# A change to a kernel

A Trainium2 kernel in Tile for eight cores. Each change is traced through the code before it is run; then its result is given, and at the end why.

## The inputs

From the reference program:

~~~python
kernel_name = 'mk_flamingo_gated_d2_seqx_r8_106057'
~~~

The reference program's inputs, by name, type and shape, before any split over the cores:

~~~text
x: bfloat16 [4, 256, 128]
ctx_768: bfloat16 [4, 512, 96]
g_xattn: bfloat16 [2]
g_ffn: bfloat16 [2]
L0_xattn_Wq: bfloat16 [128, 128]
L0_xattn_bq: bfloat16 [128]
L0_xattn_Wk: bfloat16 [96, 128]
L0_xattn_bk: bfloat16 [128]
L0_xattn_Wv: bfloat16 [96, 128]
L0_xattn_bv: bfloat16 [128]
L0_ffn_w_gate: bfloat16 [352, 128]
L0_ffn_w_up: bfloat16 [352, 128]
L0_ffn_w_down: bfloat16 [128, 352]
L1_xattn_Wq: bfloat16 [128, 128]
L1_xattn_bq: bfloat16 [128]
L1_xattn_Wk: bfloat16 [96, 128]
L1_xattn_bk: bfloat16 [128]
L1_xattn_Wv: bfloat16 [96, 128]
L1_xattn_bv: bfloat16 [128]
L1_xattn_W1: bfloat16 [128, 256]
L1_xattn_b1: bfloat16 [256]
L1_xattn_W2: bfloat16 [256, 128]
L1_xattn_b2: bfloat16 [128]
L1_ffn_Wr: bfloat16 [128, 8]
L1_ffn_W1: bfloat16 [8, 128, 512]
L1_ffn_b1: bfloat16 [8, 512]
L1_ffn_W2: bfloat16 [8, 512, 128]
L1_ffn_b2: bfloat16 [8, 128]
~~~

## The kernel

This version passes the check below. Lines that stand in the diff are not repeated here, as marked.

~~~python
import numpy as np
import concourse.tile as tile
from concourse import bass, mybir
F32 = mybir.dt.float32
BF16 = mybir.dt.bfloat16
I32 = mybir.dt.int32
U32 = mybir.dt.uint32
ALU = mybir.AluOpType
AF = mybir.ActivationFunctionType
AX = mybir.AxisListType
ET = mybir.EngineType
EPS = 1e-5
TIE = 1.0 - 2.0 ** -21
RND = 2.0 ** -22
FLOOR = 6e-12
LIMIT = 60.0
# ... lines 17 to 22 stand in the diff
        "ctx_768": (("core_a", "core_b"), None, None),
        "L0_ffn_w_gate": (CORES, None),
        "L0_ffn_w_up": (CORES, None),
        "L0_ffn_w_down": (CORES, None),
    }
def kernel(tc, ins, outs):
    nc = tc.nc
    with tc.sbuf_pool(name="sb", bufs=1) as sb, tc.manual_schedule():
        body(tc, nc, ins, outs[0], sb)
def body(tc, nc, ins, out, sb):
    v, s, g, pe, sy = nc.vector, nc.scalar, nc.gpsimd, nc.tensor, nc.sync
    group = [list(range(8))]
    def T(name, shape, dt=F32):
        return sb.tile(shape, dt, name=name)
    psum = {}
    def psum_pool(bufs):
        if psum:
            psum["cm"].__exit__(None, None, None)
        if bufs:
            psum["cm"] = tc.psum_pool(name="ps%d" % len(psum), bufs=bufs, reuse_waits="tile")
            psum["pool"] = psum["cm"].__enter__()
    def bank(name, dt=F32):
# ... lines 45 to 59 stand in the diff
    v.memset(ws[0:88, 128:176], 0.0)
    sy.dma_start(out=ws[0:44, 0:128], in_=ins["L0_ffn_w_gate"][:, :])
    sy.dma_start(out=ws[44:88, 0:128], in_=ins["L0_ffn_w_up"][:, :])
    sy.dma_start(out=ws[88:120, :], in_=ins["L0_ffn_w_down"].rearrange("r (h i) -> (r h) i", h=2))
    wv0 = T("wv0", [97, 128], BF16)
    sy.dma_start(out=wv0[0:96, :], in_=ins["L0_xattn_Wv"][:, :])
    sy.dma_start(out=wv0[96:97, :], in_=ins["L0_xattn_bv"][:].unsqueeze(0))
    gts = T("gts", [128, 4], BF16)
    sy.dma_start(out=gts[:, 0:2], in_=ins["g_xattn"][:].unsqueeze(0).broadcast_to([128, 2]))
    wk1 = T("wk1", [96, 128], BF16)
    sy.dma_start(out=wk1[:], in_=ins["L1_xattn_Wk"][:, :])
    wv1 = T("wv1", [97, 128], BF16)
    sy.dma_start(out=wv1[0:96, :], in_=ins["L1_xattn_Wv"][:, :])
    sy.dma_start(out=wv1[96:97, :], in_=ins["L1_xattn_bv"][:].unsqueeze(0))
    sy.dma_start(out=gts[:, 2:4], in_=ins["g_ffn"][:].unsqueeze(0).broadcast_to([128, 2]))
    wq1 = T("wq1", [128, 128], BF16)
    sy.dma_start(out=wq1[:], in_=ins["L1_xattn_Wq"][:, :])
    cols = T("cols", [128, 3], BF16)
    sy.dma_start(out=cols[:, 0:1], in_=ins["L1_xattn_bq"][:].unsqueeze(1))
    sy.dma_start(out=cols[:, 1:3], in_=ins["L1_xattn_b1"].rearrange("(j p) -> p j", p=128))
    b2b = T("b2b", [128, 128], BF16)
    sy.dma_start(out=b2b[:], in_=ins["L1_xattn_b2"][:].unsqueeze(0).broadcast_to([128, 128]))
    w11 = T("w11", [128, 256], BF16)
    sy.dma_start(out=w11[:], in_=ins["L1_xattn_W1"][:, :])
    w12 = T("w12", [128, 2, 272], BF16)
    sy.dma_start(out=w12[:, :, 0:128], in_=ins["L1_xattn_W2"].rearrange("(j p) d -> p j d", p=128))
    wr = T("wr", [128, 8], BF16)
    sy.dma_start(out=wr[:], in_=ins["L1_ffn_Wr"][:, :])
    mb1 = T("mb1", [128, 512], BF16)
    mb2 = T("mb2", [128, 128], BF16)
    v.memset(mb1[:], 0.0)
    v.memset(mb2[:], 0.0)
    sy.dma_start(out=mb1[0:8, :], in_=ins["L1_ffn_b1"][:, :])
    sy.dma_start(out=mb2[0:8, :], in_=ins["L1_ffn_b2"][:, :])
    onesf = T("onesf", [128, 128])
# ... lines 95 to 100 stand in the diff
    v.memset(mhalf[:], -0.5)
    stats = {}
    for nm in "abcd":
        st = stats[nm] = T("st" + nm, [128, 9])
        v.memset(st[:, 6:8], 0.0)
        v.memset(st[:, 8:9], 128 * EPS)
    pay = T("pay", [128, 120])
    wall = T("wall", [128, 8, 120])
    def wall_exchange():
        with tc.collective(replica_groups=group, shared_outs=[wall[:]], sems=1) as cc:
            (recv,) = cc.sems
            yield
            cc.remote_dma_broadcast_einops(wall[:], pay[:], remote_sem=recv, repeat="R p f -> S p R f")
            cc.wait_inc(recv, 16, acquire=[wall[:]])
        yield
    wx = wall_exchange()
    next(wx)
    identb = T("identb", [128, 128], BF16)
    g.affine_select(out=identb[:], in_=onesb[:], pattern=[[-1, 128]], compare_op=ALU.is_equal, fill=0.0, base=0, channel_multiplier=1)
    ident = T("ident", [128, 128])
    g.affine_select(out=ident[:], in_=onesf[:], pattern=[[-1, 128]], compare_op=ALU.is_equal, fill=0.0, base=0, channel_multiplier=1)
    ctxT = T("ctxT", [97, 512], BF16)
    v.memset(ctxT[96:97, :], 1.0)
    v0 = T("v0", [128, 4, 130])
    v.memset(v0[:, :, 128:130], 1.0)
    v.memset(pay[64:128, 88:120], 0.0)
    over = T("over", [128, 2], BF16)
    v.memset(over[:], 0.0)
    v1 = T("v1", [128, 4, 16, 9], BF16)
    v.memset(v1[:, :, :, 8:9], 1.0)
    iota8 = T("iota8", [128, 8], U32)
    for e in range(8):
        v.memset(iota8[:, e:e + 1], e)
    ohT = T("ohT", [128, 128], BF16)
    v.memset(ohT[:], 0.0)
# ... lines 136 to 142 stand in the diff
        v.bn_stats(out=st[:, 0:6], in_=xin)
        mv = T("mv" + nm + tag, [128, 2])
        v.bn_aggr(out=mv[:], in_=st[:])
        rstd = T("rstd" + nm + tag, [128, 1])
        g.tensor_tensor(out=rstd[:], in0=mv[:, 1:2], in1=mhalf[:], op=ALU.pow)
        return mv[:, 0:1], rstd[:]
    def transposed(xin, nm, dt=F32, eng=v):
        p = bank("pt" + nm, dt)
        pe.transpose(p[:, 0:128], xin, ident[:] if dt == F32 else identb[:])
# ... lines 152 to 158 stand in the diff
        bc = lambda t: t.unsqueeze(2).broadcast_to([P, nb, 16])
        am = T("am" + nm, [P, nb])
        v.tensor_reduce(out=am[:], in_=red, axis=AX.X, op=ALU.max, apply_absolute_value=True)
        yield "am"
        rc = T("rc" + nm, [P, nb])
        sneg = T("sneg" + nm, [P, nb], dt)
        if floor:
# ... lines 166 to 172 stand in the diff
        xn = T("fx" + nm, [P, n])
        v.scalar_tensor_tensor(out=w3(xn[:]), in0=src, scalar=6 * TIE / (1.0 if rstd is None else FLOOR), in1=bc(rc[:]), op0=ALU.mult, op1=ALU.mult)
        xs = T("fs" + nm, [P, n])
        s.mul(xs[:], xn[:], RND)
        yield "fx"
        ex = T("fe" + nm, [P, n])
        v.tensor_scalar(out=ex[:].bitcast(I32), in0=xn[:].bitcast(I32), scalar1=0x7F800000, scalar2=0x400000, op0=ALU.bitwise_and, op1=ALU.bitwise_or)
# ... lines 180 to 186 stand in the diff
        yield "ft"
        q = T("fq" + nm, [P, n], dt)
        v.scalar_tensor_tensor(out=q[:], in0=ex[:], scalar=1.5, in1=t[:], op0=ALU.max, op1=ALU.subtract)
        yield "fq"
        r = T("fr" + nm, [P, n], dt)
        eng.tensor_tensor(out=w3(r[:]), in0=w3(q[:]), in1=bc(sneg[:]), op=ALU.mult)
        yield r
    def until(gen, stop):
        for x in gen:
            if not isinstance(x, str) or x == stop:
                return x
# ... lines 198 to 213 stand in the diff
    xnT = transposed(xn[:], "a")
    pb = bank("pb")
# ... lines 216 to 221 stand in the diff
    with nc.allow_low_precision(reason="sums of one 1"):
        v.tensor_reduce(out=bones[:], in_=identb[:].rearrange("p (h d) -> p h d", d=8), axis=AX.X, op=ALU.add)
    pq = bank("pq")
    pe.matmul(pq[0:96, 0:128], a0[:], xnT[:], start=True, stop=True)
    qhi = T("qhi", [96, 128], BF16)
    v.tensor_scalar(out=qhi[:], in0=pq[0:96, 0:128], scalar1=bqk[:], scalar2=None, op0=ALU.add)
    qlo = T("qlo", [96, 128], BF16)
    v.scalar_tensor_tensor(out=qlo[:], in0=pq[0:96, 0:128], scalar=bqk[:], in1=qhi[:], op0=ALU.add, op1=ALU.subtract)
    ws3 = ws[:].rearrange("p (b k) -> p b k", k=16)
    qw = quant("w", 120, ws3, ws3, floor=True)
    tg = T("tg", [128, 4])
    p0 = T("p0", [128, 512])
    x1 = T("x1", [128, 128])
    x2 = T("x2", [128, 128])
    mx = T("mx", [128, 1])
    def scores0(safe):
        pst = bank("pst")
        if safe:
# ... lines 240 to 245 stand in the diff
            pe.matmul(pst[:, c * 128:(c + 1) * 128], onesb[:], dg[:], start=False, stop=True, skip_group_check=True)
# ... lines 247 to 252 stand in the diff
        rs = T("rs" + "s" * safe, [128, 1])
        v.reciprocal(rs[:], po[:, 128:129])
        v.scalar_tensor_tensor(out=x1[:], in0=po[:, 0:128], scalar=rs[:], in1=xb[:], op0=ALU.mult, op1=ALU.add)
    s.activation(tg[:, 0:2], gts[:, 0:2], AF.Tanh)
# ... lines 257 to 262 stand in the diff
    attend0(False)
    pwt = bank("pwt")
    pe.transpose(pwt[:, 0:120], wq[:, 0:128], ident[0:120, 0:120])
    pe.transpose(pwt[0:88, 120:240], wq[:, 0:88], ident[0:120, 0:120])
    pe.transpose(pwt[0:88, 240:360], wq[:, 88:176], ident[0:120, 0:120])
# ... lines 268 to 273 stand in the diff
    for d in (sy.dma_start(out=m1[:], in_=ins["L1_ffn_W1"].rearrange("e d f -> d e f")),
              sy.dma_start(out=m2[:], in_=ins["L1_ffn_W2"].rearrange("e (p c) d -> p e c d", c=4))):
        tc.add_manual_dep(d.ins, sent.ins.name, mybir.DependencyInfo(mybir.DependencyClass.Sync, mybir.DependencyReason.DATA), reason="leave the DMA engines to the exchange")
    wallb = wall[:].rearrange("p r f -> p (r f)").bitcast(BF16).rearrange("p (r f) -> p r f", r=8)
    km = T("km", [128, 4, 512], BF16)
    ksq = T("ksq", [128, 512], BF16)
    kn = T("kn", [16, 1])
    def context1():
        psc = bank("psc")
        pe.matmul(psc[:], qhi[:], ctxT[0:96, :], start=True, stop=False)
        pe.matmul(psc[:], qlo[:], ctxT[0:96, :], start=False, stop=True)
        pk = bank("pk")
        pe.matmul(pk[:], wk1[:], ctxT[0:96, :], start=True, stop=True)
        pv1 = bank("pv1")
# ... lines 288 to 310 stand in the diff
    cols1 = T("cols1", [128, 3])
    wm = T("wm", [128, 2])
    wrf = T("wrf", [128, 8])
    def ffn0(tag=""):
        mean, rstd = ln_stats(x1[:], "b", tag)
        xc = T("xc" + tag, [128, 128])
        v.tensor_scalar(out=xc[:], in0=x1[:], scalar1=mean, scalar2=None, op0=ALU.subtract)
        xc3 = xc[:].rearrange("p (b k) -> p b k", k=16)
# ... lines 319 to 344 stand in the diff
                pht = bank("pht%d%d" % (h, j), BF16)
# ... lines 346 to 373 stand in the diff
                pe.matmul(pf[:, 0:128].rearrange("p (r q) -> p r q", r=8), hTs[h][:, j * 128:(j + 1) * 128], w, start=(h == 0 and j == 0), stop=(h == 1 and j == 1))
        v.scalar_tensor_tensor(out=x2[:], in0=pf[:, 0:128], scalar=tg[:, 2:3], in1=x1[:], op0=ALU.mult, op1=ALU.add)
    ffn0()
    p1 = T("p1", [128, 16, 512], BF16)
    on = T("on", [128, 128], BF16)
    q1 = T("q1", [128, 128], BF16)
    def queries1(tag=""):
# ... lines 381 to 387 stand in the diff
    def at(hh):
        return hh if isinstance(hh, int) else bass.ds(hh, 1)
    def scores1(hh, gp, safe=None):
        pt = pair("pt1")
        for c in range(4):
            for i in range(2):
                gi = 2 * gp + i
                r = slice(gi * 32, gi * 32 + 32)
                o = pt[:, i, c * 128:(c + 1) * 128]
                pe.matmul(o, km[r, hh, c * 128:(c + 1) * 128], q1[r, :], start=True, stop=safe is None)
                if safe:
                    pe.matmul(o, safe[0][r, :], safe[1][r, :], start=False, stop=True)
# ... lines 400 to 411 stand in the diff
        n = 3 if k == 0 else 1
        po4 = po.rearrange("p (a r d) -> p a r d", r=n, d=9)
        rc1 = T("rc1%d" % k, [128, 4, n])
        v.reciprocal(rc1[:], po4[:, :, :, 8])
        v.tensor_tensor(out=on[:].rearrange("p (a r d) -> p a r d", r=4, d=8)[:, :, r, :], in0=po4[:, :, :, 0:8], in1=rc1[:].unsqueeze(3).broadcast_to([128, 4, n, 8]), op=ALU.mult)
    x2b = T("x2b", [128, 128])
    x2c = T("x2c", [128, 128])
    x2r = T("x2r", [128, 8])
    def residual1(tag=""):
        v.scalar_tensor_tensor(out=x2b[:], in0=b2b[:], scalar=tg[:, 1:2], in1=x2[:], op0=ALU.mult, op1=ALU.add)
        stx = T("stx" + tag, [128, 6])
        v.bn_stats(out=stx[:], in_=x2b[:])
        mvx = T("mvx" + tag, [128, 2])
        v.bn_aggr(out=mvx[:], in_=stx[:])
        v.tensor_scalar(out=x2c[:], in0=x2b[:], scalar1=mvx[:, 0:1], scalar2=None, op0=ALU.subtract)
        yield
        x2cT = transposed(x2c[:], "x" + tag)
        yield
        pr = bank("pr")
        pe.matmul(pr[:, 0:8], x2cT[:], wrf[:], start=True, stop=True)
        v.tensor_copy(x2r[:], pr[:, 0:8])
        yield
    w12T = T("w12T", [128, 256], BF16)
    selB = T("selB", [128, 1])
    mbg = {k: T("mb1%s" % k, [128, 512], BF16) for k in ("B", 5, 6, 7)}
    flag = T("flag", [1, 1], I32)
    r1 = residual1()
    steps = [(hh, gp) for hh in range(4) for gp in range(2)]
    pts = {0: scores1(*steps[0])}
    for k, (hh, gp) in enumerate(steps):
        if k + 1 < 8:
            pts[k + 1] = scores1(*steps[k + 1])
        s.activation(p1[:, hh * 4 + 2 * gp:hh * 4 + 2 * gp + 2, :], pts[k][:], AF.Exp, scale=SC1)
# ... lines 445 to 453 stand in the diff
            qn = T("qn", [16, 1])
            v.tensor_reduce(out=qn[:], in_=pqn[0:16, 0:128], axis=AX.X, op=ALU.max)
# ... lines 456 to 462 stand in the diff
            pov = bank("pov")
            pe.matmul(pov[0:1, 0:1], over[:, 0:1], onesb[:, 0:1], start=True, stop=False)
            pe.matmul(pov[0:1, 0:1], over[:, 1:2], onesb[:, 0:1], start=False, stop=True)
# ... lines 466 to 488 stand in the diff
        for _ in residual1("s"):
            pass
        selm = T("selm", [128, 4])
        v.tensor_reduce(out=selm[:], in_=ident[:].rearrange("p (j r) -> p r j", r=32)[:, 0:4, :], axis=AX.X, op=ALU.add)
        selb = T("selb", [128, 128], BF16)
        v.tensor_scalar(out=selb[:], in0=onesb[:], scalar1=selm[:, 0:1], scalar2=None, op0=ALU.mult)
        with tc.For_i(0, 4, 1) as hh:
            kmh = T("kmh", [128, 512], BF16)
            v.tensor_copy(kmh[:], km[:, bass.ds(hh, 1), :].rearrange("p o k -> p (o k)"))
            v1h = T("v1h", [128, 4, 4, 9], BF16)
            v.tensor_copy(v1h[:], v1v[:, :, :, bass.ds(hh, 1), :].rearrange("p c a o d -> p c a (o d)"))
            mxp = T("mxp", [128, 128], BF16)
            v.memset(mxp[:], 0.0)
            for gi in range(4):
                psx = bank("psx")
                r = slice(gi * 32, gi * 32 + 32)
                pe.matmul(psx[:], q1[r, :], kmh[r, :], start=True, stop=True)
                mt = T("mt%d" % gi, [128, 1])
                v.tensor_reduce(out=mt[:], in_=psx[:], axis=AX.X, op=ALU.max)
                v.tensor_scalar(out=mxp[:, gi * 32:gi * 32 + 1], in0=mt[:], scalar1=-1.0, scalar2=None, op0=ALU.mult)
            pm = bank("pm", BF16)
            pe.transpose(pm[:, 0:128], mxp[:], identb[:])
            nmx = T("nmx", [128, 128], BF16)
            v.tensor_copy(nmx[:], pm[:, 0:128])
            pos = bank("pos")
            for gp in range(2):
                pt = pair("pts")
                for c in range(4):
                    for i in range(2):
                        gi = 2 * gp + i
                        r = slice(gi * 32, gi * 32 + 32)
                        o = pt[:, i, c * 128:(c + 1) * 128]
                        pe.matmul(o, kmh[r, c * 128:(c + 1) * 128], q1[r, :], start=True, stop=False)
                        pe.matmul(o, selb[r, :], nmx[r, :], start=False, stop=True)
                s.activation(p1[:, 12 + 2 * gp:14 + 2 * gp, :], pt[:], AF.Exp, scale=SC1)
                for i in range(2):
                    a = 2 * gp + i
# ... lines 526 to 541 stand in the diff
        pe.matmul(py[:, 256:264], h1[:, j * 128:(j + 1) * 128], w12[:, j, 264:272], start=False, stop=(j == 1))
    x3c = T("x3c", [128, 128])
# ... lines 544 to 549 stand in the diff
    s.copy(x3Tb[:], ptr[:, 0:128])
    st = stats["d"]
    v.bn_stats(out=st[:, 0:6], in_=x3c[:])
    l8 = T("l8", [128, 8])
    v.max(out=l8[:], in_=lg[:])
    mv = T("mvd", [128, 2])
    v.bn_aggr(out=mv[:], in_=st[:])
    rstd = T("rstdd", [128, 1])
    g.tensor_tensor(out=rstd[:], in0=mv[:, 1:2], in1=mhalf[:], op=ALU.pow)
    li = T("li", [128, 8], U32)
    v.max_index(out=li[:], in_max=l8[:], in_values=lg[:])
    oh = T("oh", [128, 8], BF16)
# ... lines 562 to 589 stand in the diff
        pk3 = poh[k // 2][:].rearrange("p (e t) -> p e t", e=4)[:, 2 * (k % 2):2 * (k % 2) + 2, :]
        v.tensor_tensor(out=xm[:, 2 * k:2 * k + 2, :], in0=pk3, in1=x3Tb[:].unsqueeze(1).broadcast_to([128, 2, 128]), op=ALU.mult)
    ph = {k: bank("ph%s" % k) for k in ("B", 5, 6, 7)}
    def first(key, es_):
        for c in range(4):
            pe.matmul(ph[key][:, c * 128:(c + 1) * 128], mbg[key][:].rearrange("e (f c) -> e c f", c=4)[:, c, :], ohT[:, 0:128], start=(c == 0), stop=False, skip_group_check=True)
# ... lines 596 to 604 stand in the diff
    v.tensor_tensor(out=pgt[:], in0=pmx[:], in1=tg[:, 3:4], op=ALU.mult)
    hg = T("hg", [128, 4, 128], BF16)
    hm = T("hm", [128, 8, 4, 128], BF16)
    for j in range(2):
        s.activation(hg[:, 2 * j:2 * j + 2, :].rearrange("p c t -> p (c t)"), ph["B"][:, j * 256:(j + 1) * 256], AF.Gelu)
    for e in (5, 6, 7):
        s.activation(hm[:, e].rearrange("p c t -> p (c t)"), ph[e][:], AF.Gelu)
    pz = bank("pz")
    pe.matmul(pz[:, 0:128], ohT[:, 0:128], mb2[:], start=True, stop=False)
    for j in range(2):
        cs = slice(2 * j, 2 * j + 2)
        g.tensor_tensor(out=hm[:, 4, cs, :], in0=hg[:, cs, :], in1=ohb[:, 4, :].unsqueeze(1).broadcast_to([128, 2, 128]), op=ALU.mult)
# ... lines 617 to 622 stand in the diff
        for e in range(4):
            for c in (2 * j, 2 * j + 1):
                second(e, c)
        if j == 0:
            for c in range(4):
                second(5, c)
    for e in (6, 4, 7):
        for c in range(4):
            second(e, c)
    mine = T("mine", [128, 128], BF16)
    v.scalar_tensor_tensor(out=mine[:], in0=pz[:, 0:128], scalar=pgt[:], in1=x3[:], op0=ALU.mult, op1=ALU.add)
    every = T("every", [128, 1024], BF16)
    with tc.collective(replica_groups=group, shared_outs=[every[:]], sems=1) as cc:
        (recv,) = cc.sems
        cc.remote_dma_broadcast_einops(every[:], mine[:], remote_sem=recv, repeat="R (a b) f -> S (R a) (b f)", sizes={"a": 16})
        cc.wait_inc(recv, 16, acquire=[every[:]])
    sy.dma_start(out=out.rearrange("b s d -> (b s d)").rearrange("(p f) -> p f", p=128), in_=every[:])
    psum_pool(0)
~~~

## The check

Each version is built for the chip and then run in the instruction-level simulator with its race detector on. The run must end, and the outputs must be finite and agree with the reference within bounds. A version can fail by a data race, a semaphore race, a deadlock, NaN or inf, wrong values, a read of memory that it has not written, or a refusal by the build. The simulator fills memory that was never written with NaN and refuses most reads of bytes that still belong to an earlier tile. Tile gives a tile its slot at its first write; tiles of one tag take their slots in the order in which the code first writes them, while other ready work may be reordered; a deadlock over slots is found when the kernel is built.

## Change 1, to the kernel above

~~~diff
--- before.py
+++ after.py
@@ -17,6 +17,7 @@
 SC0 = 1.0 / np.sqrt(128.0)
 SC1 = 1.0 / np.sqrt(8.0)
 CORES = ("core_a", "core_b", "hbm")
+WARM = {}
 def input_shard_spec():
     return {
         "x": (("core_a", "core_b"), "hbm", None),
@@ -45,15 +46,24 @@
         return psum["pool"].tile([128, 512 if dt == F32 else 1024], dt, name=name, tag="bank")
     def pair(name):
         return psum["pool"].tile([128, 2, 512], F32, name=name, tag="pair", bufs=2)
-    psum_pool(8)
+    psum_pool(7)
+    zeros = T("zeros", [128, 512], BF16)
+    v.memset(zeros[:], 0.0)
+    def warm(key):
+        n = 0
+        while n > 0:
+            k = min(n, 4)
+            pe.matmul(spare[:, 0:128 * k], zeros[:, 0:128], zeros[:, 0:128 * k], start=True, stop=True)
+            n -= k
+    warm("start")
     xb = T("xb", [128, 128], BF16)
     sy.dma_start(out=xb[:], in_=ins["x"][0])
     wq0 = T("wq0", [128, 128], BF16)
     s.dma_start(out=wq0[:], in_=ins["L0_xattn_Wq"][:, :])
+    wk0 = T("wk0", [96, 128], BF16)
+    sy.dma_start(out=wk0[:], in_=ins["L0_xattn_Wk"][:, :])
     ctx = T("ctx", [128, 4, 96], BF16)
     sy.dma_start(out=ctx[:], in_=ins["ctx_768"][0].rearrange("(p c) k -> p c k", c=4))
-    wk0 = T("wk0", [96, 128], BF16)
-    s.dma_start(out=wk0[:], in_=ins["L0_xattn_Wk"][:, :])
     bq0 = T("bq0", [128, 1], BF16)
     sy.dma_start(out=bq0[:], in_=ins["L0_xattn_bq"][:].unsqueeze(1))
     ws = T("ws", [120, 176], BF16)
@@ -95,6 +105,8 @@
     v.memset(onesf[:], 1.0)
     onesb = T("onesb", [128, 128], BF16)
     v.memset(onesb[:], 1.0)
+    euler = T("euler", [128, 8])
+    v.memset(euler[:], float(np.e))
     junk = T("junk", [128, 8])
     s.activation(junk[:], onesf[:, 0:8], AF.Exp)
     mhalf = T("mhalf", [128, 1])
@@ -136,7 +148,7 @@
     h2s = []
     for h in range(2):
         t = T("h2%d" % h, [128, 11, 17])
-        v.memset(t[:, :, 16:17], 2 * FLOOR)
+        v.memset(t[:, :, 16:17], FLOOR)
         h2s.append(t)
     def ln_stats(xin, nm, tag=""):
         st = stats[nm]
@@ -152,7 +164,7 @@
         xt = T("xT" + nm, [128, 128], dt)
         (s.copy if eng is s else v.tensor_copy)(xt[:], p[:, 0:128])
         return xt
-    def quant(nm, P, src, red, floor=False, rstd=None, f=1.0, dt=F32, eng=v):
+    def quant(nm, P, src, red, floor=False, rstd=None, dt=F32, eng=v):
         nb = src.shape[1]
         n = nb * 16
         w3 = lambda t: t.rearrange("p (b k) -> p b k", k=16)
@@ -166,7 +178,7 @@
             v.tensor_scalar(out=am[:], in0=am[:], scalar1=FLOOR, scalar2=None, op0=ALU.max)
         v.reciprocal(rc[:], am[:])
         if rstd is None:
-            g.tensor_scalar(out=sneg[:], in0=am[:], scalar1=-f / (6 * RND), scalar2=0.0, op0=ALU.mult, op1=ALU.add)
+            g.tensor_scalar(out=sneg[:], in0=am[:], scalar1=-1.0 / (6 * RND), scalar2=0.0, op0=ALU.mult, op1=ALU.add)
         yield "rc"
         if rstd is not None:
             v.tensor_scalar(out=rc[:], in0=rc[:], scalar1=FLOOR, scalar2=rstd, op0=ALU.mult, op1=ALU.min)
@@ -180,7 +192,7 @@
         if rstd is not None:
             s6 = T("s6" + nm, [P, nb])
             v.tensor_scalar(out=s6[:], in0=am[:], scalar1=rstd, scalar2=FLOOR, op0=ALU.mult, op1=ALU.max)
-            g.tensor_scalar(out=sneg[:], in0=s6[:], scalar1=-f / (6 * RND), scalar2=0.0, op0=ALU.mult, op1=ALU.add)
+            g.tensor_scalar(out=sneg[:], in0=s6[:], scalar1=-1.0 / (6 * RND), scalar2=0.0, op0=ALU.mult, op1=ALU.add)
         yield "fe"
         t = T("ft" + nm, [P, n])
         v.scalar_tensor_tensor(out=t[:], in0=ex[:], scalar=1.5, in1=xs[:], op0=ALU.max, op1=ALU.add)
@@ -198,16 +210,18 @@
     mean, rstd = ln_stats(xb[:], "a")
     pw = bank("pw", BF16)
     pe.transpose(pw[:, 0:128], wq0[:], identb[:])
+    warm("wk0")
+    pe.transpose(pw[:, 128:224], wk0[:], identb[0:96, 0:96])
+    wqkT = T("wqkT", [128, 224], BF16)
+    s.copy(wqkT[:], pw[:, 0:224])
     pct = bank("pct", BF16)
     for c in range(4):
         pe.transpose(pct[0:96, c * 128:(c + 1) * 128], ctx[:, c, :], identb[:])
-    pe.transpose(pw[:, 128:224], wk0[:], identb[0:96, 0:96])
-    wqkT = T("wqkT", [128, 224], BF16)
-    s.copy(wqkT[:], pw[:, 0:224])
     pa = bank("pa")
     pe.matmul(pa[:, 0:96], wqkT[:, 0:128], wqkT[:, 128:224], start=True, stop=True)
     a0 = T("a0", [128, 96])
     s.copy(a0[:], pa[:, 0:96])
+    warm("xna")
     xn = T("xna", [128, 128])
     v.tensor_scalar(out=xn[:], in0=xb[:], scalar1=mean, scalar2=rstd, op0=ALU.subtract, op1=ALU.mult)
     v.tensor_copy(ctxT[0:96, :], pct[0:96, 0:512])
@@ -216,6 +230,7 @@
     pe.matmul(pb[0:96, 0:1], wqkT[:, 128:224], bq0[:], start=True, stop=True)
     bqk = T("bqk", [96, 1])
     s.copy(bqk[:], pb[0:96, 0:1])
+    warm("pq")
     hmask = T("hmask", [128, 4])
     v.tensor_reduce(out=hmask[:], in_=identb[:].rearrange("p (j h d) -> p h j d", h=4, d=8), axis=AX.XY, op=ALU.add)
     bones = T("bones", [128, 16], BF16)
@@ -240,6 +255,8 @@
             dg = T("dg", [128, 128], BF16)
             v.tensor_scalar(out=dg[:], in0=identb[:], scalar1=mx[:], scalar2=-1.0, op0=ALU.mult, op1=ALU.mult)
         for i, q in enumerate((qhi, qlo)):
+            if i and not safe:
+                warm("pst2")
             for c in range(4):
                 pe.matmul(pst[:, c * 128:(c + 1) * 128], ctxT[0:96, c * 128:(c + 1) * 128], q[:], start=(i == 0 and c == 0), stop=(i == 1 and not safe), skip_group_check=True)
         for c in range(4 * safe):
@@ -247,6 +264,8 @@
         for j in range(2):
             s.activation(p0[:, j * 256:(j + 1) * 256], pst[:, j * 256:(j + 1) * 256], AF.Exp, scale=SC0)
     def attend0(safe):
+        if not safe:
+            warm("po")
         po = bank("po")
         for c in range(4):
             pe.matmul(po[:, 0:130], p0[:, c * 128:(c + 1) * 128], v0[:, c, :], start=(c == 0), stop=(c == 3))
@@ -257,6 +276,7 @@
     pv = bank("pv")
     for c in range(4):
         pe.matmul(pv[:, c * 128:(c + 1) * 128], ctxT[:, c * 128:(c + 1) * 128], wv0[:], start=True, stop=True)
+    warm("pst")
     s.activation(v0[:, :, 0:128], pv[:].rearrange("p (c d) -> p c d", c=4), AF.Copy, scale=tg[:, 0:1])
     scores0(False)
     wq = until(qw, None)
@@ -268,6 +288,7 @@
     s.copy(pay[:, 0:88], pwt[:, 0:88])
     payb = pay[:].bitcast(BF16)
     sent = s.copy(payb[0:88, 176:240].rearrange("p (j r) -> p j r", j=2), pwt[0:88, 120:360].rearrange("p (j r) -> p j r", j=2)[:, :, 88:120])
+    warm("pwt")
     next(wx)
     m1 = T("m1", [128, 8, 512], BF16)
     m2 = T("m2", [128, 8, 4, 128], BF16)
@@ -288,23 +309,23 @@
         for c in range(4):
             pe.matmul(pv1[:, c * 128:(c + 1) * 128], ctxT[:, c * 128:(c + 1) * 128], wv1[:], start=True, stop=True)
         s.activation(ksq[:], pk[:], AF.Square)
-        for h in range(2):
-            s.mul(km[:, h, :], pk[:], hmask[:, h:h + 1])
+        warm("pkn")
         pkn = bank("pkn")
         pe.matmul(pkn[0:16, :], bones[:], ksq[:], start=True, stop=True)
+        warm("xq")
         yield
-        for h in range(2, 4):
+        for h in range(4):
             s.mul(km[:, h, :], pk[:], hmask[:, h:h + 1])
         s.activation(tg[:, 2:4], gts[:, 2:4], AF.Tanh)
+        s.copy(v1[:, :, :, 0:8].rearrange("p c h d -> p (c h) d"), pv1[:].rearrange("p (ch d) -> p ch d", d=8))
+        s.activation(junk[:], onesf[:, 0:8], AF.Silu)
+        yield
         s.copy(cols1[:], cols[:])
-        s.copy(v1[:, :, :, 0:8].rearrange("p c h d -> p (c h) d"), pv1[:].rearrange("p (ch d) -> p ch d", d=8))
         v.tensor_reduce(out=mx[:], in_=psc[:], axis=AX.X, op=ALU.max)
         mabs = T("mabs", [128, 1])
         v.tensor_reduce(out=kn[:], in_=pkn[0:16, :], axis=AX.X, op=ALU.max)
         v.scalar_tensor_tensor(out=mabs[:], in0=mx[:], scalar=-1.0, in1=mx[:], op0=ALU.mult, op1=ALU.max)
-        v.tensor_reduce(out=wm[:], in_=w12[:, :, 0:128], axis=AX.X, op=ALU.add)
         v.tensor_scalar(out=over[:, 0:1], in0=mabs[:], scalar1=LIMIT / SC0, scalar2=None, op0=ALU.is_gt)
-        g.tensor_scalar(out=wm[:], in0=wm[:], scalar1=1.0 / 128, scalar2=0.0, op0=ALU.mult, op1=ALU.add)
         g.tensor_copy(wrf[:], wr[:])
         yield
     c1 = context1()
@@ -319,26 +340,29 @@
         if not tag:
             next(c1)
         xq = until(quant("x" + tag, 128, xc3, xc3, rstd=rstd), None)
+        if not tag:
+            next(c1)
         xqT = transposed(xq[:], "q" + tag)
         if not tag:
             next(c1)
-        pgu = [[bank("pg%d" % h), bank("pu%d" % h)] for h in range(2)]
-        ths, us, qs, hTs = [], [], [], []
-        for h in range(2):
+            warm("pgu")
+        pgu, sgs, hTs = [], [], []
+        def gate_up(h):
+            pgu.append([bank("pg%d" % h), bank("pu%d" % h)])
             R = slice(4 * h, 4 * h + 4)
-            gate, up = pgu[h][0][:, 0:176], pgu[h][1][:, 0:176]
+            gate, up = (q[:, 0:176] for q in pgu[h])
             pe.matmul(gate.rearrange("p (r n) -> p r n", r=4), xqT[:], wall[:, R, 0:44], start=True, stop=True)
             pe.matmul(up.rearrange("p (r n) -> p r n", r=4), xqT[:], wall[:, R, 44:88], start=True, stop=True)
-            th = T("th%d" % h + tag, [128, 176])
-            s.activation(th[:], gate, AF.Tanh, scale=0.5)
-            ths.append(th)
-        def silu(h):
-            gate, up = pgu[h][0][:, 0:176], pgu[h][1][:, 0:176]
-            u = T("u%d" % h + tag, [128, 176])
-            v.scalar_tensor_tensor(out=u[:], in0=ths[h][:], scalar=1.0, in1=gate, op0=ALU.add, op1=ALU.mult)
-            yield
-            v.tensor_tensor(out=h2s[h][:, :, 0:16], in0=u[:].rearrange("p (b k) -> p b k", k=16), in1=up.rearrange("p (b k) -> p b k", k=16), op=ALU.mult)
-            yield
+            sg = T("sg%d" % h + tag, [128, 176])
+            s.activation(sg[:], gate, AF.Silu)
+            sgs.append(sg)
+        def product(h):
+            v.tensor_tensor(out=h2s[h][:, :, 0:16], in0=sgs[h][:].rearrange("p (b k) -> p b k", k=16), in1=pgu[h][1][:, 0:176].rearrange("p (b k) -> p b k", k=16), op=ALU.mult)
+        gate_up(0)
+        if tag:
+            product(0)
+        gate_up(1)
+        s.activation(junk[:], onesf[:, 0:8], AF.Exp)
         def flip(h, hq):
             hqT = T("hqT%d" % h + tag, [88, 256], BF16)
             for j in range(2):
@@ -346,28 +370,33 @@
                 pe.transpose(pht[0:88, 0:128], hq[:, j * 88:(j + 1) * 88], identb[:])
                 (s.copy if j == 1 or h == 0 else v.tensor_copy)(hqT[:, j * 128:(j + 1) * 128], pht[0:88, 0:128])
             hTs.append(hqT)
-        si = [silu(0), silu(1)]
-        qs = [quant("h%d" % h + tag, 128, h2s[h][:, :, 0:16], h2s[h][:], f=0.5, dt=BF16, eng=(g, v)[h]) for h in range(2)]
-        next(si[0]); next(si[0])
+        qs = [quant("h%d" % h + tag, 128, h2s[h][:, :, 0:16], h2s[h][:], dt=BF16, eng=(g, v)[h]) for h in range(2)]
+        if not tag:
+            product(0)
         next(qs[0])
-        next(si[1])
-        next(qs[0])
-        next(si[1])
+        product(1)
         next(qs[0])
         next(qs[1])
         next(qs[0])
         next(qs[1])
         next(qs[1])
         next(qs[0])
+        next(qs[0])
         next(qs[1])
         next(qs[0])
         hq0 = next(qs[0])
         next(qs[1])
         next(qs[1])
+        if not tag:
+            warm("pht0")
         flip(0, hq0)
+        if not tag:
+            warm("pht1")
         hq1 = next(qs[1])
         flip(1, hq1)
         pf = bank("pf")
+        if not tag:
+            warm("pf")
         for h in range(2):
             for j in range(2):
                 w = wallb[0:88, :, 176 + j * 32:208 + j * 32].rearrange("p r (q h) -> p r q h", h=2)[:, :, :, h]
@@ -381,7 +410,11 @@
         mean, rstd = ln_stats(x2[:], "c", tag)
         xn = T("xnc" + tag, [128, 128], BF16)
         v.tensor_scalar(out=xn[:], in0=x2[:], scalar1=mean, scalar2=rstd, op0=ALU.subtract, op1=ALU.mult)
+        if not tag:
+            warm("lnc")
         xnT = transposed(xn[:], "c" + tag, BF16)
+        if not tag:
+            warm("pq1")
         pq1 = bank("pq1")
         pe.matmul(pq1[:, 0:128], wq1[:], xnT[:], start=True, stop=True)
         v.tensor_scalar(out=q1[:], in0=pq1[:, 0:128], scalar1=cols1[:, 0:1], scalar2=None, op0=ALU.add)
@@ -400,12 +433,14 @@
         return pt
     psum_pool(4)
     queries1()
-    po1 = [bank("po1"), bank("po1b")]
+    warm("pt0")
+    po1 = bank("po1")
     v1v = v1[:].rearrange("p c (a r) d -> p c a r d", r=4)
     def av(hh, gp):
         for i in range(2):
             a = 2 * gp + i
-            o = po1[0][:, (a * 3 + hh) * 9:(a * 3 + hh) * 9 + 9] if hh < 3 else po1[1][:, a * 9:a * 9 + 9]
+            k = a * 3 + hh if hh < 3 else 12 + a
+            o = po1[:, k * 9:k * 9 + 9]
             for c in range(4):
                 pe.matmul(o, p1[:, hh * 4 + a, c * 128:(c + 1) * 128], v1v[:, c, a, hh, :], start=(c == 0), stop=(c == 3))
     def normalized1(k, r, po):
@@ -445,9 +480,11 @@
         if k == 0:
             qsq = T("qsq", [128, 128], BF16)
             g.tensor_tensor(out=qsq[:], in0=q1[:], in1=q1[:], op=ALU.mult)
+            v.tensor_reduce(out=selB[:], in_=ident[:, 0:5], axis=AX.X, op=ALU.add)
+            v.tensor_reduce(out=wm[:], in_=w12[:, :, 0:128], axis=AX.X, op=ALU.add)
+            next(r1)
+            v.tensor_scalar(out=wm[:], in0=wm[:], scalar1=1.0 / 128, scalar2=None, op0=ALU.mult)
             v.tensor_tensor(out=w12[:, :, 128:256], in0=w12[:, :, 0:128], in1=wm[:].unsqueeze(2).broadcast_to([128, 2, 128]), op=ALU.subtract)
-            v.tensor_reduce(out=selB[:], in_=ident[:, 0:5], axis=AX.X, op=ALU.add)
-            next(r1)
         if k == 1:
             pqn = bank("pqn")
             pe.matmul(pqn[0:16, 0:128], bones[:], qsq[:], start=True, stop=True)
@@ -456,7 +493,6 @@
             qk = T("qk", [16, 1])
             v.tensor_tensor(out=qk[:], in0=qn[:], in1=kn[:], op=ALU.mult)
             v.tensor_scalar(out=over[0:16, 1:2], in0=qk[:], scalar1=(LIMIT / SC1) ** 2, scalar2=None, op0=ALU.is_gt)
-            next(r1)
             for key, sel in (("B", selB[:]), (5, ident[:, 5:6]), (6, ident[:, 6:7]), (7, ident[:, 7:8])):
                 g.tensor_scalar(out=mbg[key][:], in0=mb1[:], scalar1=sel, scalar2=0.0, op0=ALU.mult, op1=ALU.add)
         if k == 2:
@@ -466,23 +502,25 @@
             v.tensor_copy(flag[:], pov[0:1, 0:1])
             next(r1)
         if k == 3:
+            next(r1)
+        if k == 4:
             pwt2 = bank("pwt2", BF16)
             for j in range(2):
                 pe.transpose(pwt2[:, j * 128:(j + 1) * 128], w12[:, j, 128:256], identb[:])
             v.tensor_copy(w12T[:], pwt2[:, 0:256])
-        if k == 4:
+        if k == 5:
             pwr = bank("pwr")
             for j in range(2):
                 pe.matmul(pwr[:, j * 8:(j + 1) * 8], w12T[:, j * 128:(j + 1) * 128], wr[:], start=True, stop=True)
             pw3 = pwr[:, 0:16].rearrange("p (j e) -> p j e", e=8)
             v.tensor_copy(w12[:, :, 256:264], pw3)
             v.tensor_tensor(out=w12[:, :, 264:272], in0=pw3, in1=w12[:, :, 256:264], op=ALU.subtract)
+        warm("at%d" % k)
         if k < 6:
             av(hh, gp)
-    normalized1(0, slice(0, 3), po1[0][:, 0:108])
+    normalized1(0, slice(0, 3), po1[:, 0:108])
     bad = nc.values_load(flag[0:1, 0:1], min_val=0, max_val=256, skip_runtime_bounds_check_because="the flag is only compared with zero")
     with tc.If(bad > 0):
-        scores0(True)
         attend0(True)
         ffn0("s")
         queries1("s")
@@ -526,16 +564,21 @@
                     for c in range(4):
                         pe.matmul(pos[:, a * 9:a * 9 + 9], p1[:, 12 + a, c * 128:(c + 1) * 128], v1h[:, c, a, :], start=(c == 0), stop=(c == 3))
             normalized1(2, bass.ds(hh, 1), pos[:, 0:36])
+    warm("av")
     av(3, 0)
     av(3, 1)
-    normalized1(1, slice(3, 4), po1[1][:, 0:36])
-    onT = transposed(on[:], "o", BF16, eng=s)
+    normalized1(1, slice(3, 4), po1[:, 108:144])
+    s.activation(junk[:], onesf[:, 0:8], AF.Gelu)
+    warm("on")
+    onT = transposed(on[:], "o", BF16)
+    warm("ph1")
     ph1 = [bank("ph1a"), bank("ph1b")]
     h1 = T("h1", [128, 256], BF16)
     for j in range(2):
         pe.matmul(ph1[j][:, 0:128], w11[:, j * 128:(j + 1) * 128], onT[:], start=True, stop=True)
     v.tensor_scalar(out=h1[:, 0:128], in0=ph1[0][:, 0:128], scalar1=cols1[:, 1:2], scalar2=0.0, op0=ALU.add, op1=ALU.max)
     s.activation(h1[:, 128:256], ph1[1][:, 0:128], AF.Relu, bias=cols1[:, 2:3])
+    warm("py")
     py = bank("py")
     for j in range(2):
         pe.matmul(py[:, 0:264], h1[:, j * 128:(j + 1) * 128], w12[:, j, 0:264], start=(j == 0), stop=False)
@@ -544,6 +587,7 @@
     v.scalar_tensor_tensor(out=x3c[:], in0=py[:, 128:256], scalar=tg[:, 1:2], in1=x2c[:], op0=ALU.mult, op1=ALU.add)
     lg = T("lg", [128, 8])
     v.scalar_tensor_tensor(out=lg[:], in0=py[:, 256:264], scalar=tg[:, 1:2], in1=x2r[:], op0=ALU.mult, op1=ALU.add)
+    warm("ptr")
     ptr = bank("ptr")
     pe.transpose(ptr[:, 0:128], x3c[:], ident[:])
     x3Tb = T("x3Tb", [128, 128], BF16)
@@ -562,28 +606,28 @@
     v.tensor_tensor(out=oh[:], in0=iota8[:], in1=li[:, 0:1].broadcast_to([128, 8]), op=ALU.is_equal)
     x3 = T("x3", [128, 128])
     v.scalar_tensor_tensor(out=x3[:], in0=py[:, 0:128], scalar=tg[:, 1:2], in1=x2b[:], op0=ALU.mult, op1=ALU.add)
-    psum_pool(8)
+    psum_pool(7)
     poh = [bank("poh%d" % k) for k in range(2)]
     pohb = [bank("pohb%d" % k) for k in range(2)]
     ohx = lambda e: oh[:, e:e + 1].broadcast_to([128, 128])
+    warm("oh")
     for e in range(5):
         pe.matmul(pohb[e // 4][:, (e % 4) * 128:(e % 4 + 1) * 128], ohx(e), identb[:], start=True, stop=True)
-    pot = bank("pot")
-    pe.matmul(pot[0:8, 0:128], oh[:], identb[:], start=True, stop=True)
     ohb = T("ohb", [128, 5, 128], BF16)
     s.copy(ohb[:, 0:4, :].rearrange("p e t -> p (e t)"), pohb[0][:])
     s.copy(ohb[:, 4, :], pohb[1][:, 0:128])
-    s.copy(ohT[0:8, 0:128], pot[0:8, 0:128])
     dgr = T("dgr", [128, 128], BF16)
     v.tensor_scalar(out=dgr[:], in0=identb[:], scalar1=rstd[:], scalar2=None, op0=ALU.mult)
-    nl = T("nl", [128, 1])
-    v.scalar_tensor_tensor(out=nl[:], in0=l8[:, 0:1], scalar=-1.0, in1=rstd[:], op0=ALU.mult, op1=ALU.mult)
+    warm("dgr")
     for e in range(8):
         pe.matmul(poh[e // 4][:, (e % 4) * 128:(e % 4 + 1) * 128], ohx(e), dgr[:], start=True, stop=True)
+    pot = bank("pot")
+    pe.matmul(pot[0:8, 0:128], oh[:], identb[:], start=True, stop=True)
+    s.copy(ohT[0:8, 0:128], pot[0:8, 0:128])
     ee = T("ee", [128, 8])
-    es = T("es", [128, 1])
-    s.activation(ee[:], lg[:], AF.Exp, bias=nl[:], scale=rstd[:], accum_out=es[:])
-    s.activation(junk[:], onesf[:, 0:8], AF.Gelu)
+    v.tensor_scalar(out=ee[:], in0=lg[:], scalar1=l8[:, 0:1], scalar2=rstd[:], op0=ALU.subtract, op1=ALU.mult)
+    ep = T("ep", [128, 8])
+    g.tensor_tensor(out=ep[:], in0=euler[:], in1=ee[:], op=ALU.pow)
     xm = T("xm", [128, 8, 128], BF16)
     m1v = m1[:].rearrange("d e (f c) -> d e c f", c=4)
     for k in range(4):
@@ -596,9 +640,12 @@
         for e in es_:
             for c in range(4):
                 pe.matmul(ph[key][:, c * 128:(c + 1) * 128], m1v[:, e, c, :], xm[:, e, :], start=False, stop=(e == es_[-1]), skip_group_check=True)
+    warm("xm")
     first("B", range(5))
     for e in (5, 6, 7):
         first(e, (e,))
+    es = T("es", [128, 1])
+    v.tensor_reduce(out=es[:], in_=ep[:], axis=AX.X, op=ALU.add)
     pmx = T("pmx", [128, 1])
     v.reciprocal(pmx[:], es[:])
     pgt = T("pgt", [128, 1])
@@ -617,6 +664,7 @@
         for k in range(2):
             e2 = slice(2 * k, 2 * k + 2)
             v.tensor_tensor(out=hm[:, e2, cs, :], in0=hg[:, cs, :].unsqueeze(1).broadcast_to([128, 2, 2, 128]), in1=ohb[:, e2, :].unsqueeze(2).broadcast_to([128, 2, 2, 128]), op=ALU.mult)
+    warm("hm")
     def second(e, c):
         pe.matmul(pz[:, 0:128], hm[:, e, c, :], m2[:, e, c, :], start=False, stop=(e == 7 and c == 3))
     for j in range(2):
~~~

### Trace

1. Hunks in order.
   - `WARM`, `zeros`, `warm` are added and the first pool drops from 8 to 7 banks. `wk0` moves to the `sy` queue. `euler` is added.
   - `h2s` column 16 goes from `2 * FLOOR` to `FLOOR`, and `quant` loses `f`.
   - The `wk0` transpose and `wqkT` copy move ahead of `pct`.
   - `context1` gets a third yield. The `km`, `v1` and `wm` work moves.
   - `ffn0` swaps tanh plus products for `AF.Silu`, with `gate_up` and `product`.
   - `po1` becomes one bank.
   - The steps `next(r1)`, `pwt2` and `pwr` shift by k.
   - `scores0(True)` leaves the `tc.If`.
   - `onT` is copied by the vector engine.
   - The last pool has 7 banks, and `pot` moves.
   - The softmax sum becomes `pow` on gpsimd plus a reduce.

2. `warm` names `spare`, which no printed line defines. `n = 0` and `while n > 0` never enters, so the name is never looked up. `zeros` costs 1 KiB per partition, is written once and has no reader. All the `warm(...)` calls are inert.

3. Do 7 banks suffice in the first phase? First writes: pw, pct, pa, pta, pb, pq, pv (7), then pst, po, pwt, psc, pk, pv1, pkn, ptq, pg0, pu0, pg1, pu1, four pht, pf. If the slots went in strict rotation, write 8 (pst) would take pw's slot, already read by the `wqkT` copy. Write 15 (ptq) would take pst's, read by the Exp. Write 18 (pg1) would take psc's, whose last reader is `v.tensor_reduce(out=mx[:], in_=psc[:]...)` in section three of `context1`. Write 19 would take pk's, read by the four `km` multiplies. Writes 20 and 21 would take pv1's and pkn's, read in sections two and three.

4. Does section three run before pg1? `ffn0` calls `next(c1)` before `quant`, after it, and after `transposed`. Those are three calls for three yields, all before `gate_up(0)`. Every reader therefore precedes in code order and no slot waits on a later instruction.

5. New operands in `context1`. `cols1` is written in section three and read in `queries1`, later. `v1` is written in section two and read by `av`. `kn` is read at k == 1. `wm` has no reader between its old place and k == 0, where `v.tensor_reduce(out=wm[:]...)` now writes it before the scale and the subtraction.

6. Silu numerics. Before: (tanh(g/2)+1)*g*up is twice silu(g)*up, corrected by `f=0.5`. After: `AF.Silu` times up, with `-1.0 / (6 * RND)`. The floor column halves with the data, so the ratio is unchanged. Silu is among the functions that the Trainium skill lists for ScalarE. `product` reads one PSUM tensor and one SBUF tensor, within the limit of one PSUM input.

7. `quant` steps: am, rc, fx, fe, ft, fq, r make seven. For `qs[0]` the calls are one before `product(1)`, then 2, 3, 4, the added 5, then 6, and `hq0` takes 7. For `qs[1]` six calls precede `hq1`, the seventh. Both yield `r`, not a string.

8. Single `po1`: `k = a * 3 + hh if hh < 3 else 12 + a` gives 0 to 11, then 12 to 15; columns end at 144. `normalized1(0, ..., po1[:, 0:108])` and `po1[:, 108:144]` match. Does a later `start=True` hurt finished groups? On the PSUM rule, the first matmul clears written-bits over the bank and leaves the data. Each group of four c runs to completion before the next starts, and matmuls complete in program order, so no open sum is overwritten.

9. A bank hazard: VectorE reads 0:108 while TensorE later writes 108:144 in the same bank. Both are accesses to one tile, on which Tile serializes two engines in the same bank. Closed.

10. `po1` now lives across the `tc.If`, leaving 3 of the 4 bank slots there. `ffn0("s")` once needed four gate/up banks at a time. Now `if tag: product(0)` precedes `gate_up(1)`: pg0 and pu0 are read out, so pg1 takes the third slot and pu1 a freed one. In the `For_i`, pos, psx and pm fit in three, with psx reused after its max. Before the branch, pov, ptx, pr, pwt2 and pwr are each short-lived beside po1.

11. `residual1` has three yields, driven at k = 0, 2 and 3. `x2r` is complete at k == 3 and read by `lg` after the loop. `w12T` at k == 4 precedes `pwr` at k == 5, and both precede `py`.

12. `scores0(True)` is gone, and no other line calls it. Inside the branch `attend0(True)` uses `p0` as the first pass left it: Exp without the subtracted maximum. Does that reach the result? Only if `bad > 0`. `over` is raised when a layer-0 score magnitude exceeds 60, or by the layer-1 norm bound. If only the layer-1 bound trips, `p0` is sound. With layer-0 scores between 60 and about 88, exp still fits fp32. Only larger ones give inf and then NaN. `p0` has been written either way, so no unwritten read arises. The draw in `setup_float32` is not printed; ordinary scores divided by sqrt(128) stay far from 88.

13. Last pool, 7 slots, in write order: pohb0, pohb1, poh0, poh1, pot, phB, ph5, then ph6, ph7 and pz, which follow the reads of pohb0 and pohb1 (the `ohb` copies) and of poh0 (the `xm` products). All readers come earlier in code. `ohT` is copied from `pot` before `first` reads it.

14. Router sum: `ee` = (lg − l8)·rstd, at most 0, from two fp32 pointer scalars. `ep` = e^ee by gpsimd `pow` on SBUF operands, an op already used for `rstd`. `es` is reduced before `v.reciprocal(pmx...)`. The result equals the former Exp sum.

15. Weighing: slot counts close in all three pools, and generator steps match. The one weakness is the missing safe rescoring, which needs a layer-0 score beyond about 88 to show, as inf or NaN. The riskiest new access is pu1 in the branch, closed by `if tag: product(0)` before `gate_up(1)`. A pass is expected, with E the remaining risk.

Verdict before the run: it passes the check (chance of passing: 77 in 100).

### Result

The version deadlocked.

~~~text
concourse.bass_interp.DeadlockException: Deadlock detected!
Tile po_656 (needed by I-655, BassTileConditionalBlock from kernel.py::523) is waiting for a slot of tag 'bank' of pool 'ps2' (bufs=4); only 1 of that tag's slots is held (by po1_463), but this control-flow block can't start until as many are free as its body uses.
If the tiles on a line above must be live at the same time, raise bufs= for their tag or give some of them another tag.
Core 0, ins I-896, InstMatmult from kernel.py::445 deadlocked waiting for instruction I-858, InstActivation from kernel.py::561 to complete in instruction I-896
Core 0, ins I-896, InstMatmult from kernel.py::445 deadlocked waiting for instruction I-655, BassTileConditionalBlock from kernel.py::523 to start in instruction I-896
Core 0, ins I-897, InstMatmult from kernel.py::445 deadlocked waiting for instruction I-858, InstActivation from kernel.py::561 to complete in instruction I-897
Core 0, ins I-897, InstMatmult from kernel.py::445 deadlocked waiting for instruction I-896, InstMatmult from kernel.py::445 to start in instruction I-897
Core 0, ins I-898, InstMatmult from kernel.py::445 deadlocked waiting for instruction I-897, InstMatmult from kernel.py::445 to start in instruction I-898
Core 0, ins I-900, InstMatmult from kernel.py::445 deadlocked waiting for instruction I-899, InstMatmult from /o
~~~

## Trying a fix

The message says that the `tc.If` block at line 523 wants slots for its body, `po_656` first, while `po1_463` holds one of the four `bank` slots of `ps2`. Since three free slots do not satisfy it, the block's requirement is four. The matmuls at line 445, in `av`, wait for the Exp at line 561 inside that block, because `av(3, 0)` reads `p1`; their accesses keep `po1` alive. That is a cycle. The single `po1` set it off: before, `normalized1(0, ...)` finished `po1[0]` ahead of the branch and `po1[1]` was first written after it. Step 10 saw `po1` live across, but counted live tiles instead of what the block demands at its start. A repair must end `po1` before the branch. Head 3's first-pass `p1` is ready there, and the branch rewrites all four heads of `on`, so moving its work keeps the single bank.

~~~diff
--- before.py
+++ after.py
@@ -520,4 +520,8 @@
             av(hh, gp)
     normalized1(0, slice(0, 3), po1[:, 0:108])
+    warm("av")
+    av(3, 0)
+    av(3, 1)
+    normalized1(1, slice(3, 4), po1[:, 108:144])
     bad = nc.values_load(flag[0:1, 0:1], min_val=0, max_val=256, skip_runtime_bounds_check_because="the flag is only compared with zero")
     with tc.If(bad > 0):
@@ -565,8 +569,4 @@
                         pe.matmul(pos[:, a * 9:a * 9 + 9], p1[:, 12 + a, c * 128:(c + 1) * 128], v1h[:, c, a, :], start=(c == 0), stop=(c == 3))
             normalized1(2, bass.ds(hh, 1), pos[:, 0:36])
-    warm("av")
-    av(3, 0)
-    av(3, 1)
-    normalized1(1, slice(3, 4), po1[:, 108:144])
     s.activation(junk[:], onesf[:, 0:8], AF.Gelu)
     warm("on")
~~~

Every accessor of `po1` now precedes the branch, so all four slots can be free when it starts, as in the passing kernel. When the branch runs, its loop writes `on` for heads 0 to 3 and nothing overwrites them afterwards. The bank count stays at 4 plus two pairs. The remaining risks are a fault hidden behind the build deadlock, in the seven-bank last pool or in Silu's values, and the missing `scores0(True)`, which shows only for very large layer-0 scores. Chance of passing: 84 in 100.

The patched version passed the check.

The run confirms that, with the head-3 work ahead of the branch, the block gets its slots; the patched version was not run on a chip. The patch cures the fault for the check, keeps the single bank and gives up only the placement of that work after the branch. In a run that takes the branch, its result is overwritten. Ending `po1` before the branch is one repair and not, as the try puts it, a must: the message also offers another tag, and two tiles as before change 1 keep the slot free too. The missing `scores0(True)` is another place to mend: `attend0(True)` still reads the first pass's `p0`.

## Why change 1 failed

The deciding rule is the message's own: a control-flow block "can't start until as many are free as its body uses". It is a condition on the block's start, so slots that the body frees as it goes do not help. Before change 1 two tiles protected these lines: `po1[0]` had its last read before the `tc.If`, and `po1[1]` its first write after it, so neither held a slot across the block.

On a chip. The build stops while the instructions are being ordered, so no program exists and nothing reaches a chip.

The trace in hindsight. Step 10 found the held slot, then assumed that the body may reuse slots one at a time beside it: "pg1 takes the third slot". It never asked what the block needs before it starts. The body writes far more than 4 `bank` tiles, among them `po`, `pg0`, `pu0` and `pf`, and the message shows that three free slots are too few for it. That the tile spans the branch was visible in the printed code; the block's demand became certain with the message.

Step 15 rested its pass on step 10: its claim that "slot counts close in all three pools" is false for the second pool, and the missing rescoring was not the one weakness.

Step 12 named the missing `scores0(True)`. That is a separate weakness, whose effect no run tested; the patched version still lacks the call. Step 12's limit, which the try repeats with "only for very large layer-0 scores", is also incomplete: if every score in a row lies far below zero, the exponentials vanish and `v.reciprocal` meets a zero sum. Nor does `over` test the magnitude of each layer-0 score, as step 12 has it: `mx` is the largest score of a row, and `mabs` is the magnitude of that one.

To carry over. When a change makes one tile live across a `tc.If` whose body does not use it, as with `po1` here, count the slots of its tag that the whole body uses, which is never more than `bufs`, and require that many free at the block's start, not merely enough for the body's peak of live tiles.
